# Bounding the number of row-scatter DMAs that GpSimd keeps in flight in the routing stage

A Trainium2 kernel in raw Bass, reviewed for correctness before it was run.

## The reference

~~~python
import numpy as np
import jax
import jax.numpy as jnp
def _softmax(x, axis=-1):
    return jax.nn.softmax(x, axis=axis)
def _gelu(x):
    return jax.nn.gelu(x, approximate=True)
def _silu(x):
    return jax.nn.silu(x)
def _sigmoid(x):
    return jax.nn.sigmoid(x)
def _layernorm(x, axis=-1, eps=1e-05):
    m = jnp.mean(x, axis=axis, keepdims=True)
    v = jnp.var(x, axis=axis, keepdims=True)
    return (x - m) / jnp.sqrt(v + eps)
def _scatter_add(tgt, idx, src, axis=0):
    return tgt.at[idx].add(src)
def _segment_sum(src, seg, n):
    return jax.ops.segment_sum(src, seg, n)
kernel_name = 'mk_macaron_d1_jaxref_r8_f661d2'
def setup_inputs(seed: int=0):
    np.random.seed(seed)
    _w = jnp.asarray
    def _L0_attn_setup():
        import jax, jax.numpy as jnp
        import numpy as np
        W_SEG = 256
        R = 4
        H = 16
        key = jax.random.key(seed)
        k0, k1, k2 = jax.random.split(key, 3)
        B, S, Hid = (2, 1024, 128)
        X = jax.random.normal(k0, (B, S, Hid), dtype=jnp.float32)
        Wq = jax.random.normal(k1, (Hid, Hid), dtype=jnp.float32) * 0.02
        bq = jnp.zeros((Hid,), jnp.float32)
        Wkv = jax.random.normal(k2, (Hid, 2 * Hid), dtype=jnp.float32) * 0.02
        bkv = jnp.zeros((2 * Hid,), jnp.float32)
        return {'X': X, 'Wq': Wq, 'bq': bq, 'Wkv': Wkv, 'bkv': bkv}
    _L0_attn_in = _L0_attn_setup()
    def _L0_ffn_setup():
        import jax, jax.numpy as jnp
        import numpy as np
        B, S, D, H, E = (4, 256, 128, 512, 8)
        key = jax.random.key(seed)
        ks = jax.random.split(key, 8)
        s_d = 1.0 / np.sqrt(D)
        s_h = 1.0 / np.sqrt(H)
        return {'x': jax.random.normal(ks[0], (B, S, D), dtype=jnp.float32), 'gate_w': jax.random.uniform(ks[1], (E, D), jnp.float32, -s_d, s_d), 'gate_b': jax.random.uniform(ks[2], (E,), jnp.float32, -s_d, s_d), 'w1': jax.random.uniform(ks[3], (E, H, D), jnp.float32, -s_d, s_d), 'b1': jax.random.uniform(ks[4], (E, H), jnp.float32, -s_d, s_d), 'w2': jax.random.uniform(ks[5], (E, D, H), jnp.float32, -s_h, s_h), 'b2': jax.random.uniform(ks[6], (E, D), jnp.float32, -s_h, s_h)}
    _L0_ffn_in = _L0_ffn_setup()
    _d = {'L0_attn_X': _L0_attn_in['X'], 'L0_attn_Wq': _L0_attn_in['Wq'], 'L0_attn_bq': _L0_attn_in['bq'], 'L0_attn_Wkv': _L0_attn_in['Wkv'], 'L0_attn_bkv': _L0_attn_in['bkv'], 'L0_ffn_gate_w': _L0_ffn_in['gate_w'], 'L0_ffn_gate_b': _L0_ffn_in['gate_b'], 'L0_ffn_w1': _L0_ffn_in['w1'], 'L0_ffn_b1': _L0_ffn_in['b1'], 'L0_ffn_w2': _L0_ffn_in['w2'], 'L0_ffn_b2': _L0_ffn_in['b2']}
    _x0 = _d['L0_attn_X']
    _d['L0_attn_X'] = jax.random.normal(jax.random.fold_in(jax.random.key(seed), 1), (32, 256, 128), dtype=_x0.dtype)
    del _x0
    return _d
def reference(L0_attn_X, L0_attn_Wq, L0_attn_bq, L0_attn_Wkv, L0_attn_bkv, L0_ffn_gate_w, L0_ffn_gate_b, L0_ffn_w1, L0_ffn_b1, L0_ffn_w2, L0_ffn_b2):
    def _L0_attn_ref(X, Wq, bq, Wkv, bkv):
        import jax, jax.numpy as jnp
        import numpy as np
        W_SEG = 256
        R = 4
        H = 16
        B, S, Hid = X.shape
        D = Hid // H
        num_points = W_SEG // R
        num_seg = S // W_SEG
        scale = 1.0 / np.sqrt(D).astype(np.float32)
        q = (X @ Wq + bq).reshape(B, S, H, D)
        kv = (X @ Wkv + bkv).reshape(B, S, 2, H, D)
        k, v = (kv[:, :, 0], kv[:, :, 1])
        base = (jnp.arange(num_seg)[:, None] * W_SEG + jnp.arange(num_points)[None, :] * R).reshape(-1)
        shift = jnp.arange(H) % R
        idx = base[None, :] + shift[:, None]
        Tq = idx.shape[1]
        idxT = idx.T
        head_ix = jnp.arange(H)[None, :]
        sq = q[:, idxT, head_ix, :]
        sk = k[:, idxT, head_ix, :]
        sv = v[:, idxT, head_ix, :]
        sq = sq.reshape(B, num_seg, num_points, H, D)
        sk = sk.reshape(B, num_seg, num_points, H, D)
        sv = sv.reshape(B, num_seg, num_points, H, D)
        scores = jnp.einsum('bsqhd,bskhd->bshqk', sq, sk) * scale
        probs = jax.nn.softmax(scores, axis=-1)
        ctx = jnp.einsum('bshqk,bskhd->bsqhd', probs, sv)
        ctx = ctx.reshape(B, Tq, H, D)
        out = jnp.zeros((B, S, H, D), ctx.dtype).at[:, idxT, head_ix, :].set(ctx)
        return out.reshape(B, S, Hid)
    def _L0_ffn_ref(x, gate_w, gate_b, w1, b1, w2, b2):
        import jax, jax.numpy as jnp
        import numpy as np
        B, S, D, H, E = (4, 256, 128, 512, 8)
        b, s, d = x.shape
        xf = x.reshape(-1, d)
        logits = xf @ gate_w.T + gate_b
        top1 = jnp.argmax(logits, axis=-1)
        out = jnp.zeros_like(xf)
        n_experts = w1.shape[0]
        for e in range(n_experts):
            h = jax.nn.relu(xf @ w1[e].T + b1[e])
            y = h @ w2[e].T + b2[e]
            out = out + jnp.where((top1 == e)[:, None], y, jnp.zeros((), y.dtype))
        return out.reshape(b, s, d)
    x = L0_attn_X
    x = x + 0.5 * _L0_ffn_ref(_layernorm(x, axis=-1), L0_ffn_gate_w, L0_ffn_gate_b, L0_ffn_w1, L0_ffn_b1, L0_ffn_w2, L0_ffn_b2)
    x = x + _L0_attn_ref(_layernorm(x, axis=-1), L0_attn_Wq, L0_attn_bq, L0_attn_Wkv, L0_attn_bkv)
    x = x + 0.5 * _L0_ffn_ref(_layernorm(x, axis=-1), L0_ffn_gate_w, L0_ffn_gate_b, L0_ffn_w1, L0_ffn_b1, L0_ffn_w2, L0_ffn_b2)
    return x
_drawn_inputs = setup_inputs
def setup_inputs(seed=0):
    import zlib
    import numpy as np
    out = dict(_drawn_inputs(seed))
    spreads = {'L0_attn_bq': (0.0, 0.8), 'L0_attn_bkv': (0.0, 0.1)}
    factors = {'L0_attn_Wq': 8.0, 'L0_attn_Wkv': 2.919}
    for name, (base, spread) in spreads.items():
        noise = np.random.default_rng([zlib.crc32(name.encode()), seed]).standard_normal(out[name].shape)
        drawn = base * np.exp(spread * noise) if base else spread * noise
        out[name] = jnp.asarray(drawn.astype(out[name].dtype))
    for name, factor in factors.items():
        out[name] = (out[name] * factor).astype(out[name].dtype)
    return out
~~~

## The kernel before

This version passed the check below.

Parts that the change does not touch are left out, as marked.

~~~python
from contextlib import ExitStack
import numpy as np
import concourse.bass as bass
from concourse import mybir
ALU = mybir.AluOpType
ACT = mybir.ActivationFunctionType
AX = mybir.AxisListType
F32 = mybir.dt.float32
BF16 = mybir.dt.bfloat16
I32 = mybir.dt.int32
U32 = mybir.dt.uint32
P = 128
HEADS, HEAD_DIM, R = 16, 8, 4
CLASS_HEADS = HEADS // R
CLASS_CH = CLASS_HEADS * HEAD_DIM
ROWS = CLASS_HEADS // 2
PAIR = 2 * (HEAD_DIM + 1)
C_IDENT, C_TRI, C_IOTA, C_LOWER, C_HEAD, C_END = 0, 128, 256, 264, 336, 340
def shape_constants(experts):
    c = np.zeros((P, C_END), np.float32)
    k = np.arange(P)
    c[:, C_IDENT:C_IDENT + P] = k[:, None] == k[None, :]
# ... lines 23 to 28 left out
def macaron_kernel(nc, x, w_qkv, b_qkv, gate_w, gate_b, w1, b1, w2, b2, consts, out):
    TOKENS, D = x.shape
    E = gate_w.shape[1]
    HID = w1.shape[2]
    HC = HID // P
    CHUNKS = TOKENS // (P * R)
    HEAD = CHUNKS * 3 // 8
    TAIL = CHUNKS * 3 // 8
    MAIN = CHUNKS - TAIL
# ... lines 38 to 42 left out
    TG_MAX = max(chunks for _, chunks, _ in groups.values()) * R
    SEQ = P // 2
    QUARTER = P // R
    LOGIT_BANKS, RANK_BANK = (4, 6, 3), 7
    GATE_BANKS = 2
    AHEAD = 2
    QUAD, EARLY_QUADS = 4, 2
    LEAST = 2
    sizes = [[chunks * R for _, chunks, buffer in groups.values() if buffer == b] for b in range(2)]
    MIN_TILES = [min(n) for n in sizes]
    MAX_TILES = [max(n) + LEAST * E for n in sizes]
    LOADED_TILES = [-(-(n + AHEAD) // QUAD) * QUAD for n in MAX_TILES]
    ROWS_CAP = [n * P for n in LOADED_TILES]
    EPS = 1e-5
    FILLS, SPARES = 4, 2
    FILL = [n * D // P // FILLS for n in ROWS_CAP]
    SCALE = float(1.0 / np.sqrt(HEAD_DIM))
    QKV = 3 * CLASS_CH
    sorted_in = [nc.dram_tensor(f"sorted_in{b}", (ROWS_CAP[b], D), F32, kind="Internal").ap() for b in range(2)]
    sorted_out = [nc.dram_tensor(f"sorted_out{b}", (MAX_TILES[b] * P, D), F32, kind="Internal").ap()
# ... lines 63 to 65 left out
    with ExitStack() as ctx:
        def sb(name, shape, dt=F32):
            return ctx.enter_context(nc.sbuf_tensor(name, shape, dt))
        def sem(name):
            return ctx.enter_context(nc.semaphore(name))
        bank = [ctx.enter_context(nc.psum_tensor(f"bank{i}", [P, 512], F32)) for i in range(8)]
# ... lines 72 to 82 left out
        gate_sb = sb("gate_sb", [P, QUARTER])
        gate_b_sb = sb("gate_b_sb", [P, E])
        wqkv_sb = sb("wqkv_sb", [P, R, QKV])
        bqkv_sb = sb("bqkv_sb", [P, R, QKV])
        x_sb = sb("x_sb", [P, CHUNKS, R * D])
        xn_sb = sb("xn_sb", [P, CHUNKS, R, D])
        kinds = {"attn": "attn", "ffn0": "ffn", "ffn1": "ffn"}
        by_use = {name: {kind: sb(f"{name}_{kind}", shape) for kind in ("attn", "ffn")} for name, shape in
                  (("stats", [P, CHUNKS * R, 6]), ("mean", [P, CHUNKS * R]), ("rstd", [P, CHUNKS * R]),
                   ("offset", [P, CHUNKS * R]))}
        stats, mean, rstd, offset = ({use: by_use[name][kind] for use, kind in kinds.items()}
                                     for name in ("stats", "mean", "rstd", "offset"))
        var = sb("var", [P, TG_MAX])
        diff = sb("diff", [P, TG_MAX])
        m2 = sb("m2", [P, TG_MAX])
        std = sb("std", [P, TG_MAX])
        xnT = sb("xnT", [P, 2, R, P])
        logitsT = sb("logitsT", [P, 2, P])
        logits = sb("logits", [P, TG_MAX, E])
        top = sb("top", [P, TG_MAX])
        hit = sb("hit", [P, TG_MAX, E])
        first = sb("first", [P, TG_MAX])
        onehot = sb("onehot", [P, TG_MAX, E], BF16)
        place = sb("place", [P, TG_MAX, E])
        tiles_i = sb("tiles_i", [P, E], I32)
        starts_m = sb("starts_m", [P, E + 1, E])
        starts_f = sb("starts_f", [P, E + 1])
        starts = {k: sb(f"starts_{k[0]}{k[1]}", [P, E + 1], I32) for k in phases}
        rows_f = sb("rows_f", [P, TG_MAX])
        rows = {k: sb(f"rows_{k[0]}{k[1]}", [P, groups[k][1] * R], U32) for k in phases}
        zeros = sb("zeros", [P, max(FILL)])
        tiles = [sb(f"tiles{b}", [P, LOADED_TILES[b], D]) for b in range(2)]
        x_stage = sb("x_stage", [P, D])
        xT = sb("xT", [P, P])
        hT = sb("hT", [P, HC, P])
        V_SLOTS = 3
        qk = sb("qk", [P, 2, R, CLASS_CH])
        q_by_class = sb("q_by_class", [P, R, P])
        k_by_head = sb("k_by_head", [P, CLASS_HEADS, P])
        v_pairs = sb("v_pairs", [P, V_SLOTS, R, ROWS, 2, PAIR])
        row_max = sb("row_max", [P, R * CLASS_HEADS])
        probs = sb("probs", [P, 2, R, CLASS_HEADS * SEQ])
        probsT = sb("probsT", [P, R * ROWS, P])
        inv_sum = sb("inv_sum", [P, R * CLASS_HEADS])
        attended = sb("attended", [P, R * CLASS_HEADS, HEAD_DIM])
        consts_loaded, weights_loaded = sem("consts_loaded"), sem("weights_loaded")
        XL = 8
        x_loaded = [sem(f"x_loaded{i}") for i in range(XL)]
        experts_loaded, halved = sem("experts_loaded"), sem("halved")
        gate_cleared = sem("gate_cleared")
        zeros_ready = sem("zeros_ready")
        padded = [sem(f"padded{b}") for b in range(2)]
        spares_filled = sem("spares_filled")
        blocks_cleared = sem("blocks_cleared")
        v_done = sem("v_done")
        var_ready, std_ready = sem("var_ready"), sem("std_ready")
        rstd_ready = sem("rstd_ready")
        xn_ready = [sem(f"xn_ready{c}") for c in range(CHUNKS)]
        xnT_done, xnT_copied = sem("xnT_done"), sem("xnT_copied")
        logitsT_done, logitsT_copied = sem("logitsT_done"), sem("logitsT_copied")
        logits_done, onehot_ready, ranks_done = sem("logits_done"), sem("onehot_ready"), sem("ranks_done")
        routed = sem("routed")
        scattered = {k: sem(f"scattered_{k[0]}{k[1]}") for k in phases}
        tiles_loaded = {k: sem(f"tiles_loaded_{k[0]}{k[1]}") for k in phases}
        early_loaded = {k: sem(f"early_loaded_{k[0]}{k[1]}") for k in phases if k[1] == 1}
        x_staged = {k: sem(f"x_staged_{k[0]}{k[1]}") for k in phases}
        xT_done = {k: sem(f"xT_done_{k[0]}{k[1]}") for k in phases}
        xT_copied = {k: sem(f"xT_copied_{k[0]}{k[1]}") for k in phases}
        h_done = {k: sem(f"h_done_{k[0]}{k[1]}") for k in phases}
        relu_v = {k: sem(f"relu_v_{k[0]}{k[1]}") for k in phases}
        relu_a = {k: sem(f"relu_a_{k[0]}{k[1]}") for k in phases}
        y_done = {k: sem(f"y_done_{k[0]}{k[1]}") for k in phases}
        y_copied = {k: sem(f"y_copied_{k[0]}{k[1]}") for k in phases}
        y_stored = {k: sem(f"y_stored_{k[0]}{k[1]}") for k in phases}
        gather_begun, pe_finished, v_finished = sem("gather_begun"), sem("pe_finished"), sem("v_finished")
        gathered = [sem(f"gathered{c}") for c in range(CHUNKS)]
        ffn_added = [sem(f"ffn_added{c}") for c in range(CHUNKS)]
        qkv_done, qk_ready, v_ready = sem("qkv_done"), sem("qk_ready"), sem("v_ready")
        qT_done, q_ready, kT_done, k_ready = sem("qT_done"), sem("q_ready"), sem("kT_done"), sem("k_ready")
        scores_done, shifted, exp_done = sem("scores_done"), sem("shifted"), sem("exp_done")
        probsT_done, probsT_copied = sem("probsT_done"), sem("probsT_copied")
        ctx_done, ctx_used = sem("ctx_done"), sem("ctx_used")
        out_stored = sem("out_stored")
        block = ctx.enter_context(nc.Block())
        norm_phase = {step: i for i, step in enumerate(norms)}
        transposed = [("ffn0", 0, CHUNKS), ("attn", 0, MAIN), ("ffn1", 0, MAIN), ("attn", MAIN, TAIL),
                      ("ffn1", MAIN, TAIL)]
        norm_at = {step: i for i, step in enumerate(
            (use, at + j) for use, at, chunks in transposed for j in range(chunks))}
        batch_of = {(use, at + j): (use, at) for (use, at), chunks in norms.items() for j in range(chunks)}
        norm_round = {"ffn0": 1, "attn": 2, "ffn1": 3}
        deviations = {0: {HEAD - 4: [("attn", HEAD)], HEAD - 2: [("attn", HEAD + 2)], HEAD: [("ffn1", 0)],
                          MAIN - 1: [("attn", MAIN)]},
                      MAIN: {}}
        late_moments = {0: {}, MAIN: {}}
        for c in range(HEAD, MAIN):
            late_moments[0].setdefault(c - HEAD, []).append(c)
        for c in range(MAIN, CHUNKS):
            late_moments[0].setdefault(min(MAIN - HEAD + c - MAIN, MAIN - 2), []).append(c)
        FIRST_NORM = E // 2
        ACT_SCALED = {0: HEAD - 2, 2: HEAD - 1}
        ACT_SCALED_LAST = {0: CHUNKS - 2, 2: CHUNKS - 1}
        POOL_SCALED = 5
        EARLY = (CHUNKS - HEAD) // 2
        def score_batches(k):
            tg = groups[k][1] * R
            return [slice(i, min(tg, i + 4 * R)) for i in range(0, tg, 4 * R)]
        onehot_base = {k: sum(len(score_batches(p)) for p in phases[:i]) for i, k in enumerate(phases)}
        logits_base = {k: sum(groups[p][1] for p in phases[:i]) for i, k in enumerate(phases)}
        route_phase = {k: i for i, k in enumerate(phases)}
        attention_runs = [(0, MAIN), (MAIN, TAIL)]
        def end_of(eng, k, e):
            eng.wait_ge(routed, route_phase[k] + 1)
            return eng.value_load(starts[k][0:1, e + 1:e + 2], min_val=LEAST * (e + 1),
                                  max_val=MAX_TILES[groups[k][2]])
        def expert_bounds(eng, k):
            return [0] + [end_of(eng, k, e) for e in range(E)]
        def expert_total(eng, k):
            return eng.value_load(starts[k][0:1, E:E + 1], min_val=LEAST * E, max_val=MAX_TILES[groups[k][2]])
        def add_ffn(eng, f, c):
            eng.wait_ge(gathered[c], 16 * R * (f + 1))
            eng.tensor_tensor(x_sb[:, c, :], x_sb[:, c, :], xn_sb[:, c, :, :].rearrange("p r d -> p (r d)"),
                              ALU.add).then_inc(ffn_added[c], 1)
        def scale(eng, use, c):
            for r in range(R):
                i = c * R + r
                last = eng.tensor_scalar(xn_sb[:, c, r, :], x_sb[:, c, r * D:(r + 1) * D], mean[use][:, i:i + 1],
                                         rstd[use][:, i:i + 1], ALU.subtract, ALU.mult)
            last.then_inc(xn_ready[c], 1)
        @block.sync
        def _(sp):
            per = CHUNKS // XL
            for i in range(XL):
                sp.dma_start(x_sb[:, i * per:(i + 1) * per, :],
                             x_chunks[:, i * per:(i + 1) * per, :]).then_inc(x_loaded[i], 16)
            def pad(b):
                fill = sorted_in[b].rearrange("(n p k) d -> n p (k d)", p=P, n=FILLS)
                for n in range(FILLS):
                    sp.dma_start(fill[n], zeros[:, 0:FILL[b]]).then_inc(padded[b], 16)
            sp.wait_ge(zeros_ready, 1)
            pad(0)
            sp.dma_start(w1_sb[:], w1).then_inc(experts_loaded, 16)
            sp.dma_start(b1_sb[:], b1).then_inc(experts_loaded, 16)
            sp.dma_start(w2_sb[:], w2).then_inc(experts_loaded, 16)
            sp.dma_start(b2_sb[:], b2.partition_broadcast(P)).then_inc(experts_loaded, 16)
            pad(1)
            def fill_spares():
                for b in range(2):
                    spare = sorted_out[b][MIN_TILES[b] * P:MAX_TILES[b] * P, :].rearrange("(p k) d -> p (k d)", p=P)
                    for n in range(SPARES):
                        w = spare.shape[1] // SPARES
                        sp.dma_start(spare[:, n * w:(n + 1) * w], zeros[:, 0:w]).then_inc(spares_filled, 16)
            def load_tiles(k, behind):
                _, chunks, b = groups[k]
                quads_in = sorted_in[b].rearrange("(m q p) d -> m p q d", p=P, q=QUAD)
                sp.wait_ge(scattered[k], 16 * chunks * R)
                total = expert_total(sp, k)
                if not behind:
                    sp.dma_start(tiles[b][:, 0:QUAD, :], quads_in[0]).then_inc(tiles_loaded[k], 16)
                with sp.Fori(behind or 1, (total + (AHEAD + QUAD - 1)) // QUAD) as m:
                    sp.wait_ge(tiles_loaded[k], 16 * m)
                    sp.dma_start(tiles[b][:, bass.ds(QUAD * m, QUAD), :],
                                 quads_in[bass.ds(m, 1)]).then_inc(tiles_loaded[k], 16)
            def store_tiles(k):
                b = groups[k][2]
                tiles_out = sorted_out[b].rearrange("(n p) d -> n p d", p=P)
                with sp.Fori(0, expert_total(sp, k)) as i:
                    sp.wait_ge(y_copied[k], i + 2)
                    sp.dma_start(tiles_out[bass.ds(i, 1)], tiles[b][:, bass.ds(i, 1), :]).then_inc(y_stored[k], 16)
            for f in range(2):
                load_tiles((f, 0), 0)
                if f == 0:
                    fill_spares()
                    sp.wait_ge(spares_filled, 16 * 2 * SPARES)
                store_tiles((f, 0))
                load_tiles((f, 1), EARLY_QUADS)
                store_tiles((f, 1))
            for c in range(CHUNKS):
                sp.wait_ge(ffn_added[c], 2)
                sp.dma_start(out_chunks[:, c, :], x_sb[:, c, :]).then_inc(out_stored, 16)
            sp.wait_ge(out_stored, 16 * CHUNKS)
        @block.gpsimd
        def _(pool):
            nc.gpsimd.memset(gate_sb[:], 0.0).then_inc(gate_cleared, 1)
            nc.gpsimd.memset(zeros[:], 0.0).then_inc(zeros_ready, 1)
            nc.gpsimd.memset(q_by_class[:], 0.0).then_inc(blocks_cleared, 1)
            nc.gpsimd.memset(v_pairs[:], 0.0).then_inc(blocks_cleared, 1)
            pool.wait_ge(blocks_cleared, 2)
            for h in range(2):
                s = slice(h * SEQ, (h + 1) * SEQ)
                at = h * (HEAD_DIM + 1) + HEAD_DIM
                for slot in range(V_SLOTS):
                    columns = v_pairs[s, slot, :, :, :, at:at + 1].rearrange("p r w b o -> p r (w b o)")
                    nc.gpsimd.memset(columns, 1.0).then_inc(blocks_cleared, 1)
            pool.wait_ge(blocks_cleared, 2 + 2 * V_SLOTS)
            def scatter(k):
                at, chunks, b = groups[k]
                pool.wait_ge(routed, route_phase[k] + 1)
                pool.wait_ge(padded[b], 16 * FILLS)
                for t in range(chunks * R):
                    pool.indirect_dma_start(
                        out=sorted_in[b], out_offset=bass.IndirectOffsetOnAxis(ap=rows[k][:, t:t + 1], axis=0),
                        in_=xn_sb[:, at + t // R, t % R, :], in_offset=None).then_inc(scattered[k], 16)
            def gather(k):
                at, chunks, b = groups[k]
                pool.wait_ge(spares_filled, 16 * 2 * SPARES)
                pool.wait_ge(y_stored[k], 16 * expert_total(pool, k))
                pool.sem_inc(gather_begun, 1)
                for j in range(chunks + 1):
                    if j < chunks:
                        for r in range(R):
                            t = j * R + r
                            pool.indirect_dma_start(
                                out=xn_sb[:, at + j, r, :], out_offset=None, in_=sorted_out[b],
                                in_offset=bass.IndirectOffsetOnAxis(ap=rows[k][:, t:t + 1], axis=0),
                            ).then_inc(gathered[at + j], 16)
                    if j >= 1 and k != phases[-1]:
                        add_ffn(pool, k[0], at + j - 1)
            def scale_some(step, chunks):
                pool.wait_ge(rstd_ready, norm_phase[step] + 1)
                for c in range(step[1], step[1] + chunks):
                    scale(pool, step[0], c)
            def load_early(k):
                _, chunks, b = groups[k]
                pool.wait_ge(scattered[k], 16 * chunks * R)
                quads_in = sorted_in[b].rearrange("(m q p) d -> m p q d", p=P, q=QUAD)
                for m in range(EARLY_QUADS):
                    pool.dma_start(tiles[b][:, QUAD * m:QUAD * (m + 1), :],
                                   quads_in[m]).then_inc(early_loaded[k], 16)
            scatter((0, 0))
            scatter((0, 1))
            load_early((0, 1))
            gather((0, 0))
            scale_some(("attn", 0), POOL_SCALED)
            gather((0, 1))
            scale_some(("ffn1", 0), HEAD)
            scale_some(("attn", MAIN), TAIL // 2)
            scatter((1, 0))
            scatter((1, 1))
            load_early((1, 1))
            gather((1, 0))
            gather((1, 1))
        @block.scalar
        def _(act):
            act.dma_start(cst[:], consts).then_inc(consts_loaded, 16)
            act.dma_start(gate_b_sb[:], gate_b.partition_broadcast(P)).then_inc(weights_loaded, 16)
            act.dma_start(wqkv_sb[:], w_qkv).then_inc(weights_loaded, 16)
            act.dma_start(bqkv_sb[:], b_qkv.partition_broadcast(P)).then_inc(weights_loaded, 16)
            act.wait_ge(gate_cleared, 1)
            act.dma_start(gate_sb[:, 0:E], gate_w).then_inc(weights_loaded, 16)
            def deviation(step):
                act.wait_ge(var_ready, norm_phase[step] + 1)
                n = norms[step] * R
                nc.scalar.activation(std[:, 0:n], var[:, 0:n], ACT.Sqrt).then_inc(std_ready, 1)
            def scale_a(use, c):
                act.wait_ge(rstd_ready, norm_phase[batch_of[use, c]] + 1)
                for r in range(R):
                    i = c * R + r
                    last = nc.scalar.activation(xn_sb[:, c, r, :], x_sb[:, c, r * D:(r + 1) * D], ACT.Identity,
                                                bias=offset[use][:, i:i + 1], scale=rstd[use][:, i:i + 1])
                last.then_inc(xn_ready[c], 1)
            def copy_xnT(n, banks=1):
                act.wait_ge(xnT_done, n + 1)
                nc.scalar.activation(xnT[:, n % 2, :, :], bank[n % banks][:, :], ACT.Copy).then_inc(xnT_copied, 1)
            def experts(k, bounds, between=None):
                act.wait_ge(experts_loaded, 64)
                act.sem_inc(relu_a[k], HC // 2)
                def copy_xT(i):
                    act.wait_ge(xT_done[k], i + 1)
                    nc.scalar.activation(xT[:], bank[6][:, 0:P], ACT.Copy).then_inc(xT_copied[k], 1)
                copy_xT(0)
                for e in range(E):
                    with act.Fori(bounds[e], bounds[e + 1]) as i:
                        for c in range(0, HC // 2):
                            act.wait_ge(h_done[k], HC * i + c + 1)
                            nc.scalar.activation(hT[:, c, :], bank[c][:, 0:P], ACT.Relu,
                                                 bias=b1_sb[:, e * HC + c:e * HC + c + 1]).then_inc(relu_a[k], 1)
                        copy_xT(i + 1)
                    if between:
                        between(e)
            def attention(at, chunks):
                base = norm_at["attn", at]
                def split_q(j):
                    act.wait_ge(qT_done, at + j + 1)
                    for r in range(R):
                        s = slice(r * CLASS_CH, (r + 1) * CLASS_CH)
                        last = nc.scalar.activation(q_by_class[s, r, :], bank[2][s, 0:P], ACT.Copy)
                    last.then_inc(q_ready, 1)
                def split_k(j):
                    act.wait_ge(kT_done, at + j + 1)
                    for h in range(CLASS_HEADS):
                        last = nc.scalar.activation(k_by_head[:, h, :], bank[3][:, 0:P], ACT.Copy,
                                                    scale=head_mask[:, h:h + 1])
                    last.then_inc(k_ready, 1)
                def softmax_exp(j):
                    n = at + j
                    for s in range(2):
                        act.wait_ge(shifted, 2 * n + s + 1)
                        part = probs[:, n % 2, 2 * s:2 * s + 2, :]
                        nc.scalar.activation(part, part, ACT.Exp, scale=SCALE).then_inc(exp_done, 1)
                def copy_probsT(j):
                    n = at + j
                    for s in range(2):
                        act.wait_ge(probsT_done, 2 * n + s + 1)
                        nc.scalar.activation(probsT[:, 4 * s:4 * s + 4, :], bank[6 + s][:, :],
                                             ACT.Copy).then_inc(probsT_copied, 1)
                copy_xnT(base)
                copy_xnT(base + 1)
                for j in range(2):
                    split_q(j)
                    split_k(j)
                softmax_exp(0)
                for j in range(chunks):
                    if j + 2 < chunks:
                        copy_xnT(base + j + 2)
                    if POOL_SCALED <= at + j + 3 < MAIN:
                        scale_a("attn", at + j + 3)
                    copy_probsT(j)
                    for step in deviations[at].get(j, ()):
                        deviation(step)
                    if j + 2 < chunks:
                        split_q(j + 2)
                        split_k(j + 2)
                    if j + 1 < chunks:
                        softmax_exp(j + 1)
            def gate(k, inside=(), scaled=None):
                at, chunks, _ = groups[k]
                for j in range(chunks + 1):
                    if j == 1:
                        for step in inside:
                            deviation(step)
                    if j < chunks:
                        copy_xnT(norm_at[f"ffn{k[0]}", at + j], GATE_BANKS)
                    if j >= 1:
                        i = j - 1
                        act.wait_ge(logitsT_done, logits_base[k] + i + 1)
                        nc.scalar.activation(logitsT[:, i % 2, :], bank[(2, 5)[i % 2]][:, 0:P],
                                             ACT.Copy).then_inc(logitsT_copied, 1)
                    for use, c in (scaled or {}).get(j, ()):
                        scale_a(use, c)
            def first_attn(e):
                if e == FIRST_NORM:
                    deviation(("attn", 0))
            deviation(("ffn0", 0))
            gate((0, 0), scaled={j: [("ffn0", c)] for j, c in ACT_SCALED.items()})
            deviation(("ffn0", HEAD))
            gate((0, 1))
            act.wait_ge(experts_loaded, 64)
            nc.scalar.activation(w2_sb[:], w2_sb[:], ACT.Copy, scale=0.5).then_inc(halved, 1)
            nc.scalar.activation(b2_sb[:], b2_sb[:], ACT.Copy, scale=0.5).then_inc(halved, 1)
            next_bounds = [0]
            experts((0, 0), expert_bounds(act, (0, 0)), lambda e: next_bounds.append(end_of(act, (0, 1), e)))
            experts((0, 1), next_bounds, first_attn)
            act.wait_ge(blocks_cleared, 2 + 2 * V_SLOTS)
            attention(*attention_runs[0])
            gate((1, 0), [("ffn1", HEAD)])
            attention(*attention_runs[1])
            deviation(("ffn1", MAIN))
            gate((1, 1), scaled={j: [("ffn1", c)] for j, c in ACT_SCALED_LAST.items()})
            next_bounds = [0]
            experts((1, 0), expert_bounds(act, (1, 0)), lambda e: next_bounds.append(end_of(act, (1, 1), e)))
            experts((1, 1), next_bounds)
        @block.vector
        def _(dve):
            count = [0]
            def done(ins):
                count[0] += 1
                return ins.then_inc(v_done, 1)
            def own():
                dve.wait_ge(v_done, count[0])
            dve.wait_ge(consts_loaded, 16)
            done(nc.vector.tensor_copy(tri[:], cst[:, C_TRI:C_TRI + P]))
            done(nc.vector.memset(ones[:], 1.0))
            def moments(use, c):
                for r in range(R):
                    done(nc.vector.bn_stats(stats[use][:, c * R + r, :], x_sb[:, c, r * D:(r + 1) * D]))
            def variance(step):
                use, at = step
                n = norms[step] * R
                t = slice(at * R, at * R + n)
                own()
                mu = mean[use][:, t]
                me, mo = stats[use][:, t, 1], stats[use][:, t, 4]
                done(nc.vector.tensor_tensor(mu, me, mo, ALU.add))
                done(nc.vector.tensor_tensor(diff[:, 0:n], me, mo, ALU.subtract))
                done(nc.vector.tensor_tensor(m2[:, 0:n], stats[use][:, t, 2], stats[use][:, t, 5], ALU.add))
                own()
                done(nc.vector.tensor_scalar(mu, mu, 0.5, None, ALU.mult))
                done(nc.vector.tensor_tensor(diff[:, 0:n], diff[:, 0:n], diff[:, 0:n], ALU.mult))
                done(nc.vector.tensor_scalar(m2[:, 0:n], m2[:, 0:n], 1.0 / D, EPS, ALU.mult, ALU.add))
                own()
                if norm_phase[step]:
                    dve.wait_ge(std_ready, norm_phase[step])
                nc.vector.scalar_tensor_tensor(out=var[:, 0:n], in0=diff[:, 0:n], scalar=0.25, in1=m2[:, 0:n],
                                               op0=ALU.mult, op1=ALU.add).then_inc(var_ready, 1)
            def invert(step):
                use, at = step
                n = norms[step] * R
                dve.wait_ge(std_ready, norm_phase[step] + 1)
                t = slice(at * R, at * R + n)
                done(nc.vector.reciprocal(rstd[use][:, t], std[:, 0:n]))
# ... lines 484 to 866 left out
def kernel(L0_attn_X, L0_attn_Wq, L0_attn_bq, L0_attn_Wkv, L0_attn_bkv, L0_ffn_gate_w, L0_ffn_gate_b,
# ... lines 868 to 890 left out
    for name, a in arrays.items():
        a = np.ascontiguousarray(a)
        maps[f"in_{name}"] = a
        args.append(nc.dram_tensor(f"in_{name}", a.shape, mybir.dt.from_np(a.dtype), kind="ExternalInput").ap())
    args.append(nc.dram_tensor("out_x", arrays["x"].shape, F32, kind="ExternalOutput").ap())
# ... lines 896 to 899 left out
~~~

## The change

The scatter step sends each token tile's normalised rows to their expert-sorted places in DRAM with one indirect DMA per tile. The change limits how many of these DMAs the Pool queue keeps outstanding. From the fifth tile on, the queue first waits on the group's `scattered` semaphore, so that about one chunk of `R` = 4 scatters is in flight and descriptor-ring pressure stays low. Destinations, sources and the final counts that the loaders wait for stay as they were.

~~~diff
--- before.py
+++ after.py
@@ -279,8 +279,10 @@
                 at, chunks, b = groups[k]
                 pool.wait_ge(routed, route_phase[k] + 1)
                 pool.wait_ge(padded[b], 16 * FILLS)
                 for t in range(chunks * R):
+                    if t >= R:
+                        pool.wait_ge(scattered[k], 16 * (t - R + 1))
                     pool.indirect_dma_start(
                         out=sorted_in[b], out_offset=bass.IndirectOffsetOnAxis(ap=rows[k][:, t:t + 1], axis=0),
                         in_=xn_sb[:, at + t // R, t % R, :], in_offset=None).then_inc(scattered[k], 16)
             def gather(k):
~~~

## The check

The check is the build for the chip, then a run in the instruction-level simulator with its race detector on. The run must end, and the outputs must be finite and agree with the reference within bounds. The ways it can end:

A. it passes
B. a data race: two accesses to the same memory (SBUF, PSUM or DRAM) that nothing orders, a PSUM bank conflict among them
C. a semaphore race: a wait that different increments can meet, or an increment or clear that is not ordered with a wait and can change what the wait sees
D. deadlock or hang: instructions wait on each other for ever, whether the build finds the cycle, the simulator stops, or the run times out
E. NaN or inf turns up in an output or on the way
F. wrong values: finite, but they differ from the reference by more than the check allows
G. a read of memory that was never written or still holds another tile's data, or an access out of bounds
H. the build refuses the kernel: no space, an operand or instruction that the hardware rules do not allow, or a check of the builder such as low-precision accumulation
I. the chip stops the program with an error

## The review, before the run

**Sizes.** `x` has 32·256 = 8192 tokens, so `CHUNKS` = 8192/512 = 16. That gives `HEAD` = `TAIL` = 6 and `MAIN` = 10. The groups hold 6 or 10 chunks, so `scatter(k)` issues 24 or 40 indirect DMAs, each doing `.then_inc(scattered[k], 16)`.

**Deadlock.** At trip t, t DMAs have been issued and will bring the semaphore to 16·t. The wait asks for 16·(t−3), which is always less. The DMAs depend on nothing that Pool does later, and `routed` and `padded` are waited for before the loop. Pool is held longer before `load_early` and `gather`, but no scatter ahead of them depends on those. No cycle appears.

**Final counts.** `sp.wait_ge(scattered[k], 16 * chunks * R)` and the same line in `load_early` ask for 384 or 640, the sum of all increments. Each `k` has its own semaphore and nothing clears it. These waits are unambiguous and unchanged.

**Memory.** The source `xn_sb[:, at + t // R, t % R, :]`, the row indices `rows[k]` and the destination `sorted_in[b]` are as before. Zero padding is ordered first by `pool.wait_ge(padded[b], 16 * FILLS)`. The new waits can only delay a scatter, so no new pair of accesses becomes unordered.

**Shapes, numerics and space.** No tile, operand, dtype or arithmetic changes. `wait_ge` with a Python integer is used all over this kernel. No new NaN or unwritten read can come from it.

**The new wait itself.** This is the place that deserves the least trust. Take t = 4: `pool.wait_ge(scattered[k], 16 * (t - R + 1))` waits for 16. DMAs 0, 1, 2 and 3 have all been issued with no wait between them, and together they owe 64.

The intended meaning is that DMA 0 has finished. But 16 can be met by DMA 1, 2 or 3 finishing first. On the chip it can also be met by some engines' +1 from each of the four. At t = 5 the wait is for 32 with five DMAs issued and 80 possible. The ambiguity continues to the last trip, with up to 64 more owed than the wait needs.

Sharing the Pool queue does not repair this. The Trainium skill's DMA page (DMA: Bandwidth & Descriptors) says that two DMAs on one engine or queue are not ordered in completion. It also says that two in-flight DMAs sharing a semaphore can satisfy an intermediate count before the earlier one has landed, and it advises one semaphore per in-flight slot.

The rest of the visible code keeps to that discipline. `load_tiles` uses an intermediate count, but does `sp.wait_ge(tiles_loaded[k], 16 * m)` before each next load, so its increments form a chain. The gathers have one semaphore per chunk and wait for all `16 * R * (f + 1)`. `x_loaded` has eight semaphores. `padded`, `spares_filled`, `experts_loaded` and `out_stored` are waited for at their full sums. The new line is the only visible wait below the sum of concurrently outstanding DMA increments.

No data hangs on which scatter finished, because the wait guards only the issue of the next one. The values would therefore come out right. A detector that checks semaphores would still report a wait that several unordered increments can meet, at t = 4 of the first `scatter((0, 0))`. The way to pass is if it treats the Pool queue's completions as FIFO, or checks only waits that order memory.

A window of four can be kept with four semaphores used in rotation by t % R. Each is then waited for at the full sum of its own increments before it is used again.

**Chances.** A 0.14, B 0.03, C 0.78, D 0.02, E 0.00, F 0.01, G 0.01, H 0.01, I 0.00.

Forecast: C

## The result

The version failed with a semaphore race.

~~~text
SemaphoreRace: Pool (I-411) waits for semaphore $146 scattered_00 >= 16, which can be met by Pool (I-399) (incremented it to 16) and also by Pool (I-408) (incremented it to 64): on hardware the wait may pass after either.
~~~

## The repair

A later version passed the same check. Against the failing version:

~~~diff
--- before.py
+++ after.py
@@ -136,19 +136,19 @@
         blocks_cleared = sem("blocks_cleared")
         v_done = sem("v_done")
         var_ready, std_ready = sem("var_ready"), sem("std_ready")
         rstd_ready = sem("rstd_ready")
         xn_ready = [sem(f"xn_ready{c}") for c in range(CHUNKS)]
         xnT_done, xnT_copied = sem("xnT_done"), sem("xnT_copied")
         logitsT_done, logitsT_copied = sem("logitsT_done"), sem("logitsT_copied")
         logits_done, onehot_ready, ranks_done = sem("logits_done"), sem("onehot_ready"), sem("ranks_done")
         routed = sem("routed")
-        scattered = {k: sem(f"scattered_{k[0]}{k[1]}") for k in phases}
+        scattered = {k: [sem(f"scattered_{k[0]}{k[1]}_{r}") for r in range(R)] for k in phases}
         tiles_loaded = {k: sem(f"tiles_loaded_{k[0]}{k[1]}") for k in phases}
         early_loaded = {k: sem(f"early_loaded_{k[0]}{k[1]}") for k in phases if k[1] == 1}
         x_staged = {k: sem(f"x_staged_{k[0]}{k[1]}") for k in phases}
         xT_done = {k: sem(f"xT_done_{k[0]}{k[1]}") for k in phases}
         xT_copied = {k: sem(f"xT_copied_{k[0]}{k[1]}") for k in phases}
         h_done = {k: sem(f"h_done_{k[0]}{k[1]}") for k in phases}
         relu_v = {k: sem(f"relu_v_{k[0]}{k[1]}") for k in phases}
         relu_a = {k: sem(f"relu_a_{k[0]}{k[1]}") for k in phases}
         y_done = {k: sem(f"y_done_{k[0]}{k[1]}") for k in phases}
@@ -229,19 +229,20 @@
             def fill_spares():
                 for b in range(2):
                     spare = sorted_out[b][MIN_TILES[b] * P:MAX_TILES[b] * P, :].rearrange("(p k) d -> p (k d)", p=P)
                     for n in range(SPARES):
                         w = spare.shape[1] // SPARES
                         sp.dma_start(spare[:, n * w:(n + 1) * w], zeros[:, 0:w]).then_inc(spares_filled, 16)
             def load_tiles(k, behind):
                 _, chunks, b = groups[k]
                 quads_in = sorted_in[b].rearrange("(m q p) d -> m p q d", p=P, q=QUAD)
-                sp.wait_ge(scattered[k], 16 * chunks * R)
+                for r in range(R):
+                    sp.wait_ge(scattered[k][r], 16 * chunks)
                 total = expert_total(sp, k)
                 if not behind:
                     sp.dma_start(tiles[b][:, 0:QUAD, :], quads_in[0]).then_inc(tiles_loaded[k], 16)
                 with sp.Fori(behind or 1, (total + (AHEAD + QUAD - 1)) // QUAD) as m:
                     sp.wait_ge(tiles_loaded[k], 16 * m)
                     sp.dma_start(tiles[b][:, bass.ds(QUAD * m, QUAD), :],
                                  quads_in[bass.ds(m, 1)]).then_inc(tiles_loaded[k], 16)
             def store_tiles(k):
                 b = groups[k][2]
@@ -275,22 +276,22 @@
                     columns = v_pairs[s, slot, :, :, :, at:at + 1].rearrange("p r w b o -> p r (w b o)")
                     nc.gpsimd.memset(columns, 1.0).then_inc(blocks_cleared, 1)
             pool.wait_ge(blocks_cleared, 2 + 2 * V_SLOTS)
             def scatter(k):
                 at, chunks, b = groups[k]
                 pool.wait_ge(routed, route_phase[k] + 1)
                 pool.wait_ge(padded[b], 16 * FILLS)
                 for t in range(chunks * R):
                     if t >= R:
-                        pool.wait_ge(scattered[k], 16 * (t - R + 1))
+                        pool.wait_ge(scattered[k][t % R], 16 * (t // R))
                     pool.indirect_dma_start(
                         out=sorted_in[b], out_offset=bass.IndirectOffsetOnAxis(ap=rows[k][:, t:t + 1], axis=0),
-                        in_=xn_sb[:, at + t // R, t % R, :], in_offset=None).then_inc(scattered[k], 16)
+                        in_=xn_sb[:, at + t // R, t % R, :], in_offset=None).then_inc(scattered[k][t % R], 16)
             def gather(k):
                 at, chunks, b = groups[k]
                 pool.wait_ge(spares_filled, 16 * 2 * SPARES)
                 pool.wait_ge(y_stored[k], 16 * expert_total(pool, k))
                 pool.sem_inc(gather_begun, 1)
                 for j in range(chunks + 1):
                     if j < chunks:
                         for r in range(R):
                             t = j * R + r
@@ -300,19 +301,20 @@
                             ).then_inc(gathered[at + j], 16)
                     if j >= 1 and k != phases[-1]:
                         add_ffn(pool, k[0], at + j - 1)
             def scale_some(step, chunks):
                 pool.wait_ge(rstd_ready, norm_phase[step] + 1)
                 for c in range(step[1], step[1] + chunks):
                     scale(pool, step[0], c)
             def load_early(k):
                 _, chunks, b = groups[k]
-                pool.wait_ge(scattered[k], 16 * chunks * R)
+                for r in range(R):
+                    pool.wait_ge(scattered[k][r], 16 * chunks)
                 quads_in = sorted_in[b].rearrange("(m q p) d -> m p q d", p=P, q=QUAD)
                 for m in range(EARLY_QUADS):
                     pool.dma_start(tiles[b][:, QUAD * m:QUAD * (m + 1), :],
                                    quads_in[m]).then_inc(early_loaded[k], 16)
             scatter((0, 0))
             scatter((0, 1))
             load_early((0, 1))
             gather((0, 0))
             scale_some(("attn", 0), POOL_SCALED)
~~~

## Why

**The fault.** Three facts make it. Every scatter of group k increments one semaphore, through `.then_inc(scattered[k], 16)`. The loop issues the first four scatters with no wait between them. The new line then waits on that same semaphore for only part of what they owe:

`pool.wait_ge(scattered[k], 16 * (t - R + 1))`

**The count.** `R` is 4, so the first trip with a wait is t = 4, and it asks for 16 · (4 − 4 + 1) = 16. No other trip asks for 16, so the message is about the wait of trip 4 in `scatter((0, 0))`. By then trips 0 to 3 have each issued an indirect DMA owing 16, or 64 in all.

The message gives both ends of this range. One DMA "incremented it to 16" (I-399) and another "incremented it to 64" (I-408). These are the first and fourth increments in the simulated order, and both belong to DMAs issued before the wait.

Nothing orders the four completions. The one that arrives first and reaches 16 need not be DMA 0, so passing the wait does not show which scatter has finished.

The same holds on every later trip. At trip t the DMAs issued owe 16t and the wait asks for 16(t − 3), so 48 increments are always spare. Only the first case was reported. That the later trips would be reported too is not run.

**The repair.** Three of its parts form the cure:
- `scattered` becomes a list of `R` semaphores per group.
- The DMA increments `scattered[k][t % R]`.
- The wait becomes `pool.wait_ge(scattered[k][t % R], 16 * (t // R))`.

At trip 4, semaphore 0 has one increment issued, from DMA 0, and the wait asks for exactly 16. At trip 8, DMAs 0 and 4 have been issued on it, owing 32, and the wait asks for 32. DMA 4 was itself issued only after DMA 0 had completed.

On each semaphore the increments therefore form a chain, and each wait asks for the full sum issued so far. Only one state of the semaphore can meet it. This is a cure and not a silencing: trip t now really waits for the DMA of trip t − 4, which the single counter never ensured.

The two changed waits, in `load_tiles` and `load_early`, follow from the split. Each semaphore receives `chunks` increments of 16, so the loops over `r` ask for `16 * chunks` on each of the four. Together these are the old total of `16 * chunks * R`. The old forms were not at fault, because they waited for the complete sum, but the split makes the change necessary. No line of the repair is unrelated.

**Other ways, and what stays open.** Removing the new wait also clears the check, since the version before the change has no such wait and passed. That gives up the limit on scatters in flight. Whether the limit gains anything is not settled: no timing is shown.

## On a chip

The outputs would most likely be right on a chip: by the code, the wait guards only the issue of the next scatter, and both readers of `sorted_in` in the printed code wait for the full sum. The limit itself would be unreliable, because the Trainium skill's page "DMA: Bandwidth & Descriptors" says that the 16 increments of a DMA issued from GpSimd come from separate engines and that concurrent DMAs can fill an intermediate count together, so more than four scatters could be in flight. No chip run is shown.

## The review in hindsight

The forecast was right, and it named the exact trip and value of the message. The deciding step was the count at t = 4: "DMAs 0, 1, 2 and 3 have all been issued with no wait between them, and together they owe 64", set against a wait for 16. The review then kept harmless data apart from an ambiguous semaphore. It did not let the fact that "no data hangs on which scatter finished" turn into a pass. The rotation by t % R that it proposed is the repair that passed.

One number is wrong. The review says the ambiguity continues "with up to 64 more owed than the wait needs". The excess is 16t − 16(t − 3) = 48 on every trip, which its own figures show: 64 against 16, then 80 against 32. The verdict does not depend on it.

## What to carry to other kernels

When a throttle is added to a stream of DMAs, compare each wait's value with the sum of all increments already issued on that semaphore. If the wait asks for less and the DMAs are not chained, different completions can meet it, even when all were issued from one queue. For a window of N, use N semaphores in rotation, so that each wait asks for the full sum on its own semaphore, and change every waiter on the old total to match. The race detector rejected such a wait here even though it guards only the issue of the next DMA.
